# A change to a kernel

A Trainium2 kernel in raw Bass. Each change is traced through the code before it is run; then its result is given, and at the end why.

## The inputs

From the reference program:

~~~python
kernel_name = 'mk_xattn_ffn_d1_seqx_r4_7411a9'
~~~

The reference program's inputs, by name, type and shape:

~~~text
x: float32 [2, 512, 256]
ctx_1024: float32 [2, 1024, 256]
L0_xattn_cos: float32 [1024, 32]
L0_xattn_sin: float32 [1024, 32]
L0_xattn_ln_lat_g: float32 [256]
L0_xattn_ln_lat_b: float32 [256]
L0_xattn_ln_ctx_g: float32 [256]
L0_xattn_ln_ctx_b: float32 [256]
L0_xattn_Wq: float32 [256, 1024]
L0_xattn_Wkv: float32 [256, 2048]
L0_xattn_Wo: float32 [1024, 256]
L0_xattn_bo: float32 [256]
L0_ffn_wg: float32 [256, 8]
L0_ffn_W: float32 [8, 256, 256]
L0_ffn_b: float32 [8, 256]
~~~

## The kernel

This version passes the check below. Parts that the changes do not touch are left out, as marked.

~~~python
import concourse.bass as bass
from concourse import mybir
from concourse.alu_op_type import AluOpType as ALU
from contextlib import ExitStack
import math
FP32 = mybir.dt.float32
FP32R = mybir.dt.float32r
BF16 = mybir.dt.bfloat16
ACT = mybir.ActivationFunctionType
AX = mybir.AxisListType
PART = 128
BANK = 512
HEADS, DHEAD = 16, 64
EPS = 1e-5
CLIP = 11.0
SCALE = DHEAD ** -0.5
E_MIN, E_MAX = math.exp(-CLIP), math.exp(CLIP)
def xattn_moe_kernel(nc, x, ctx_1024, cos, sin, lat_g, lat_b, ctx_g, ctx_b, Wq, Wkv, Wo, bo, wg, W, b, out):
    BATCH, N, DIM = x.shape
    S = ctx_1024.shape[1]
    E = wg.shape[1]
    INNER = HEADS * DHEAD
    KT = DIM // PART
    NT = BATCH * N // PART
    NTB = N // PART
    ST = S // PART
    STA = BATCH * ST
    PAIRS = HEADS // 2
    PW = 2 * DHEAD
    PIECES = ST // 2
    CAP = BATCH * N // E
    assert BATCH == 2 and N == BANK and PW == PART and DIM == 256 and ST == 8
    x_v = x.rearrange("b (t p) d -> p (b t) d", p=PART)
    out_v = out.rearrange("b (t p) d -> p (b t) d", p=PART)
    ctx_v = ctx_1024.rearrange("b (t p) d -> p (b t) d", p=PART)
# ... lines 36 to 43 left out
    with es:
        def sb(name, shape, dt=FP32):
            return es.enter_context(nc.sbuf_tensor(name, shape, dt))
        def over(name, shape, place):
            return nc.alloc_sbuf_tensor_at(name, shape, FP32, offset=place)
        def sem(name):
            return es.enter_context(nc.semaphore(name))
        x_sb = sb("x_sb", [PART, NT, DIM])
        ctx_space = -(-nc.sbuf_base // 32) * 32
        ctxT_h = sb("ctxT_h", [PART, KT, STA * PART], FP32R)
        ctxT_l = sb("ctxT_l", [PART, KT, STA * PART], FP32R)
        x_space = -(-nc.sbuf_base // 32) * 32
        xT_h = sb("xT_h", [PART, KT, BATCH * N], FP32R)
        xT_l = sb("xT_l", [PART, KT, BATCH * N], FP32R)
# ... lines 58 to 62 left out
        P_SLOTS = 4
# ... lines 64 to 66 left out
        sinT = sb("sinT", [PART, ST, 2, 2, DHEAD // 2])
# ... lines 68 to 74 left out
        k_rot = sb("k_rot", [PART, 2, 2 * PW])
        k_nat = sb("k_nat", [PART, 2, 4, 2, DHEAD], FP32R)
# ... lines 77 to 85 left out
        lng = sb("lng", [PART, 4, KT])
        bo_b = sb("bo_b", [PART, DIM])
        wg_sb = sb("wg_sb", [PART, KT, E])
        b_sb = sb("b_sb", [E, DIM])
        GR = STA + NT
        bn = sb("bn", [PART, GR, 6])
        mv = sb("mv", [PART, GR, 2])
        var = sb("var", [PART, GR])
        std = sb("std", [PART, GR])
# ... lines 95 to 112 left out
        ctx_n = attn_T[:, 0:4, :].rearrange("p a (t d) -> p (a t) d", d=DIM)
        x_n = probs[:, :, :, :].rearrange("p a h (t d) -> p (a h t) d", d=DIM)[:, 0:NT, :]
        full = psum_acc[:, :, :].rearrange("p b (c n) -> p (b c) n", n=BANK)
        WT = over("WT", [PART, KT, E, DIM], ctx_space)
# ... lines 117 to 123 left out
        psum = es.enter_context(nc.psum_tensor("psum", [PART, 8, BANK], FP32))
        scores = [psum[:, 0:2, :], psum[:, 2:4, :]]
        PROJ = (4, 5)
        o_ps = psum[:, 6, :]
        den_ps = psum[:, 7, :]
        scratch = nc.dram_tensor("rden_scratch", [BATCH, 2 * N], FP32, kind="Internal").ap()
        x_loaded, ctx_loaded, consts_loaded = sem("x_loaded"), sem("ctx_loaded"), sem("consts_loaded")
        cs_loaded, tail_loaded, consts_made = sem("cs_loaded"), sem("tail_loaded"), sem("consts_made")
        dve_step = sem("dve_step")
        pool_step = sem("pool_step")
        var_ready, std_ready = sem("var_ready"), sem("std_ready")
        ctx_normed, x_normed = sem("ctx_normed"), sem("x_normed")
        turned, turned_high, turned_low = sem("turned"), sem("turned_high"), sem("turned_low")
        w_turned, w_copied = sem("w_turned"), sem("w_copied")
        w_loaded, w_high, w_split = sem("w_loaded"), sem("w_high"), sem("w_split")
        kv_done, kt_done, q_done = sem("kv_done"), sem("kt_done"), sem("q_done")
        v_copied, kt_copied, q_copied, q_split = sem("v_copied"), sem("kt_copied"), sem("q_copied"), sem("q_split")
        rope_terms, rope_sums, k_ready = sem("rope_terms"), sem("rope_sums"), sem("k_ready")
        s_done, exp_done, clipped, summed = sem("s_done"), sem("exp_done"), sem("clipped"), sem("summed")
        av_done, o_copied, den_done, den_copied = sem("av_done"), sem("o_copied"), sem("den_done"), sem("den_copied")
        den_turned, rden_made, rden_stored = sem("den_turned"), sem("rden_made"), sem("rden_stored")
# ... lines 145 to 151 left out
        ffn_done, ffn_added, out_stored = sem("ffn_done"), sem("ffn_added"), sem("out_stored")
        UNITS = 2 * PAIRS
        last_unit = UNITS - 1
        TURNS = 4 * BATCH * KT // 2 + BATCH * KT
        CTX_TURNS = BATCH * KT * (ST // 4)
        def above_zero(value):
            return not isinstance(value, int) or value > 0
        def turn_group(g):
            if g < CTX_TURNS:
                t4, k = divmod(g, KT)
                cols = slice(4 * t4 * PART, (4 * t4 + 4) * PART)
                return ctx_n, 4 * t4, k, ctxT_h[:, k, cols], ctxT_l[:, k, cols], 2
            t4, k = divmod(g - CTX_TURNS, KT)
            cols = slice(4 * t4 * PART, (4 * t4 + 4) * PART)
            return x_n, 4 * t4, k, xT_h[:, k, cols], xT_l[:, k, cols], 0
        def kv_bank(p):
            return 0 if p == 0 else 1
        block = es.enter_context(nc.Block())
        @block.sync
        def _(sp):
            sp.dma_start(x_sb[:, :, :], x_v).then_inc(x_loaded, 16)
            for h in range(4):
                sp.dma_start(ctx_n[:, 4 * h:4 * h + 4, :], ctx_v[:, 4 * h:4 * h + 4, :]).then_inc(ctx_loaded, 16)
            def count(value):
                return value if isinstance(value, int) else sp.snap(sp.to_reg(value))
            sp.dma_start(w_raw[:, :, 0, :], Wq_v[:, :, 0:PW]).then_inc(w_loaded, 16)
            for c in range(2):
                sp.dma_start(w_raw[:, :, 1 + c, :], Wkv_v[:, :, c, 0:PW]).then_inc(w_loaded, 16)
            for h in range(2):
                sp.dma_start(cosT[:, :, h, 0, :], cos_v).then_inc(cs_loaded, 16)
                sp.dma_start(cosT[:, :, h, 1, :], cos_v).then_inc(cs_loaded, 16)
                sp.dma_start(sinT[:, :, h, 0, :], sin_v).then_inc(cs_loaded, 16)
                sp.dma_start(sinT[:, :, h, 1, :], sin_v).then_inc(cs_loaded, 16)
            sp.dma_start(wo_sb[:, :, :], Wo_v).then_inc(tail_loaded, 16)
            sp.dma_start(wg_sb[:, :, :], wg_v).then_inc(tail_loaded, 16)
            sp.dma_start(b_sb[:, :], b).then_inc(tail_loaded, 16)
            def sum_counts(u):
                return count(u - 1), count(u + 1), count(16 * (u + 1))
            def spread_sums(counts, b_):
                before, done, stored = counts
                sp.wait_ge(den_copied, done)
                for h in range(2):
                    sp.dma_start(den_t[64 * h:64 * h + 64, b_, :], den_sb[32 * h:32 * h + 1, b_, :]).then_inc(den_turned, 16)
                sp.wait_ge(rden_made, done)
                sp.dma_start(scratch[b_, :].rearrange("(p c) -> p c", c=8), rden_t[:, b_, :]).then_inc(rden_stored, 16)
                sp.wait_ge(rden_stored, stored)
                if above_zero(before):
                    sp.wait_ge(heads_normed, before)
                for h in range(2):
                    sp.dma_start(rden_b[64 * h:64 * h + 64, b_, :],
                                 scratch[b_:b_ + 1, h * N:(h + 1) * N].broadcast_to([64, N])).then_inc(rden_spread, 16)
            def iteration(i, first=False):
                if not first:
                    sums_1 = sum_counts(2 * i - 1)
                sums_0 = sum_counts(2 * i)
                if not first:
                    spread_sums(sums_1, 1)
                spread_sums(sums_0, 0)
            iteration(0, first=True)
            with sp.Fori(1, PAIRS - 1) as i:
                iteration(i)
            spread_sums(sum_counts(last_unit - 2), 1)
            sp.wait_ge(kv_done, PIECES * UNITS)
            sp.dma_start(W_nat[:, :, :], W_v).then_inc(tail_loaded, 16)
            spread_sums(sum_counts(last_unit - 1), 0)
            spread_sums(sum_counts(last_unit), 1)
            for g in range(BATCH):
                sp.wait_ge(ffn_added, (g + 1) * NTB * E)
                sp.dma_start(out_v[:, g * NTB:(g + 1) * NTB, :], acc[:, g * NTB:(g + 1) * NTB, :]).then_inc(out_stored, 16)
            sp.wait_ge(out_stored, 16 * BATCH)
        @block.gpsimd
        def _(pool):
            steps = [0]
            def then(ins):
                steps[0] += 1
                ins.then_inc(pool_step, 1)
                pool.wait_ge(pool_step, steps[0])
            then(nc.gpsimd.memset(ident[:, :], 0.0))
            nc.gpsimd.affine_select(out=ident[:, :], in_=ident[:, :], compare_op=ALU.not_equal, fill=1.0, base=0,
                                    pattern=[[-1, PART]], channel_multiplier=1).then_inc(consts_made, 1)
            nc.gpsimd.memset(ones[:, :], 1.0).then_inc(consts_made, 1)
            with nc.allow_non_contiguous_dma(reason="256 values each"):
                for n, v in enumerate((lat_g, lat_b, ctx_g, ctx_b)):
                    pool.dma_start(lng[:, n, :], v.rearrange("(k p) -> p k", p=PART)).then_inc(consts_loaded, 16)
            pool.dma_start(bo_b[:, :], bo.rearrange("(o n) -> o n", o=1).broadcast_to([PART, DIM])).then_inc(consts_loaded, 16)
            one = ones[:, 0:1].unsqueeze(2).unsqueeze(3)
            def split_pair(i):
                pool.wait_ge(w_loaded, 48 * (i + 1))
                if above_zero(4 * i):
                    pool.wait_ge(q_done, 4 * i)
                raw_q = w_raw[:, :, 0, :].rearrange("p k (h d) -> p k h d", h=2)
                nc.gpsimd.tensor_tensor(wkv_h[:, :, :, :], w_raw[:, :, 1:3, :], one.broadcast_to([PART, KT, 2, PW]),
                                        ALU.mult).then_inc(w_high, 1)
                for c in range(2):
                    nc.gpsimd.tensor_copy(wq_h[:, :, :, c, :], raw_q).then_inc(w_high, 1)
                pool.wait_ge(w_high, 3 * (i + 1))
                nc.gpsimd.tensor_tensor(wkv_l[:, :, :, :], w_raw[:, :, 1:3, :], wkv_h[:, :, :, :].bitcast(FP32),
                                        ALU.subtract).then_inc(w_split, 1)
                for c in range(2):
                    nc.gpsimd.tensor_tensor(wq_l[:, :, :, c, :], raw_q, wq_h[:, :, :, c, :].bitcast(FP32),
                                            ALU.subtract).then_inc(w_split, 1)
            pool.wait_ge(consts_made, 2)
            split_pair(0)
            nc.gpsimd.memset(ones_b[:, :], 1.0).then_inc(consts_made, 1)
            then(nc.gpsimd.memset(upper_b[:, :], 0.0))
            nc.gpsimd.affine_select(out=upper_b[:, :], in_=upper_b[:, :], compare_op=ALU.is_ge, fill=1.0, base=0,
                                    pattern=[[-1, PART]], channel_multiplier=1).then_inc(consts_made, 1)
            for e in range(E):
                last = nc.gpsimd.memset(rank_w[:, e:e + 1], float(E - e))
            last.then_inc(consts_made, 1)
            pool.wait_ge(x_normed, 2)
            pool.wait_ge(consts_loaded, 80)
            for t in range(NT):
                last = nc.gpsimd.tensor_tensor(x_sb[:, t, :], x_sb[:, t, :], bo_b[:, :], ALU.add)
            last.then_inc(bias_added, 1)
            split_pair(1)
            with pool.Fori(2, PAIRS) as i:
                split_pair(i)
        @block.scalar
        def _(act):
            act.wait_ge(var_ready, 1)
            nc.scalar.activation(std[:, :], var[:, :], ACT.Sqrt).then_inc(std_ready, 1)
            act.wait_ge(var_ready, 2)
            nc.scalar.activation(std[:, 0:NT], var[:, 0:NT], ACT.Sqrt).then_inc(std_ready, 1)
            act.wait_ge(consts_loaded, 80)
            for g in range(TURNS):
                _, _, k, high, _, c = turn_group(g)
                act.wait_ge(turned, g + 1)
                if g >= 4:
                    act.wait_ge(turned_low, g - 3)
                for dst in (full[:, g % 4, :], high):
                    nc.scalar.activation(dst, psum[:, g % 8, :], ACT.Identity, scale=lng[:, c, k:k + 1],
                                         bias=lng[:, c + 1, k:k + 1]).then_inc(turned_high, 1)
            def copy_w(g):
                ep, k = divmod(g, KT)
                act.wait_ge(w_turned, g + 1)
                nc.scalar.copy(WT[:, k, 2 * ep:2 * ep + 2, :],
                               psum[:, PROJ[g % 2], :].rearrange("p (e f) -> p e f", e=2)).then_inc(w_copied, 1)
            def copy_v(w, bw, p):
                act.wait_ge(kv_done, PIECES * w + p + 1)
                nc.scalar.copy(v_sb[:, bw, 2 * p:2 * p + 2, :],
                               psum[:, PROJ[kv_bank(p)], 2 * PW:4 * PW].rearrange("p (t n) -> p t n", t=2)).then_inc(v_copied, 1)
            def copy_kt(w, bw, p):
                act.wait_ge(kt_done, PIECES * w + p + 1)
                nc.scalar.copy(k_stack[:, bw, :, 2 * p * PART:(2 * p + 2) * PART],
                               psum[:, PROJ[0], :].rearrange("p (h s) -> p h s", h=2)).then_inc(kt_copied, 1)
            def copy_q(w, bw, h):
                act.wait_ge(q_done, 2 * w + h + 1)
                nc.scalar.copy(q_high[:, bw, h, :], psum[:, PROJ[1], :]).then_inc(q_copied, 1)
            def copy_o(u, b_):
                act.wait_ge(av_done, ST * (u + 1))
                if above_zero(u - 1):
                    act.wait_ge(heads_normed, u - 1)
                nc.scalar.copy(o_raw[:, b_, :], o_ps).then_inc(o_copied, 1)
            def copy_den(u, b_):
                act.wait_ge(den_done, u + 1)
                if above_zero(u - 1):
                    act.wait_ge(den_turned, 32 * (u - 1))
                nc.scalar.copy(den_sb[:, b_, :], den_ps[0:64, :]).then_inc(den_copied, 1)
            def load_pair(i):
                cols = bass.ds(i * PW, PW)
                act.wait_ge(w_split, 3 * i)
                act.dma_start(w_raw[:, :, 0, :], Wq_v[:, :, cols]).then_inc(w_loaded, 16)
                for c in range(2):
                    act.dma_start(w_raw[:, :, 1 + c, :], Wkv_v[:, :, c, cols]).then_inc(w_loaded, 16)
            def unit(u, b_, before=True, after=True, load=None):
                w, bw = u + 1, 1 - b_
                for j in range(ST):
                    if j == 1 and load is not None:
                        load_pair(load)
                    c = ST * u + j
                    act.wait_ge(s_done, c + 1)
                    if above_zero(c - P_SLOTS + 1):
                        act.wait_ge(av_done, c - P_SLOTS + 1)
                        jp = (j - P_SLOTS) % ST
                        act.wait_ge(summed, (ST - 1) * (u if j >= P_SLOTS else u - 1) + max(jp, 1))
                    nc.scalar.activation(probs[:, j % P_SLOTS, :, :], scores[j % 2], ACT.Exp, scale=SCALE).then_inc(exp_done, 1)
                    if before and j == 0:
                        copy_o(u - 1, bw)
                    if before and j == 1:
                        copy_den(u - 1, bw)
                    if after:
                        if j < PIECES:
                            copy_v(w, bw, j)
                        if 2 <= j < 2 + PIECES:
                            copy_kt(w, bw, j - 2)
                        if 4 <= j < 6:
                            copy_q(w, bw, j - 4)
                    else:
                        copy_w(j)
            for p in range(PIECES):
                copy_v(0, 0, p)
                copy_kt(0, 0, p)
            for h in range(2):
                copy_q(0, 0, h)
            unit(0, 0, before=False, load=1)
            unit(1, 1)
            with act.Fori(1, PAIRS - 1) as i:
# ... lines 350 to 354 left out
            copy_den(last_unit, 1)
            for g in range(BATCH):
                ts = slice(g * NTB, (g + 1) * NTB)
                act.wait_ge(var_ready, 3 + g)
                nc.scalar.activation(std[:, ts], var[:, ts], ACT.Sqrt).then_inc(std_ready, 1)
                for k in range(KT):
                    act.wait_ge(x1_turned, KT * g + k + 1)
                    nc.scalar.copy(x_1T[:, k, g * N:(g + 1) * N], psum[:, 6 + k, :]).then_inc(x1T_copied, 1)
                act.wait_ge(shifted_made, g + 1)
                nc.scalar.activation(expd[:, ts, :], shifted[:, ts, :], ACT.Exp).then_inc(expd_made, 1)
                act.wait_ge(weight_turned, g + 1)
                nc.scalar.copy(weight_T[:, g * N:(g + 1) * N], psum[0:E, 4, :]).then_inc(weightT_copied, 1)
        @block.vector
        def _(dve):
            steps = [0]
            def then(ins):
                steps[0] += 1
                ins.then_inc(dve_step, 1)
                dve.wait_ge(dve_step, steps[0])
            def inverse_std(sl, ready):
                dve.wait_ge(std_ready, ready)
                then(nc.vector.reciprocal(rs_a[:, sl], std[:, sl]))
                then(nc.vector.tensor_tensor(rs_b[:, sl], rs_a[:, sl], rs_a[:, sl], ALU.mult))
                then(nc.vector.tensor_tensor(rs_b[:, sl], rs_b[:, sl], var[:, sl], ALU.mult))
                then(nc.vector.tensor_scalar(rs_b[:, sl], rs_b[:, sl], -0.5, 1.5, ALU.mult, ALU.add))
                then(nc.vector.tensor_tensor(rstd[:, sl], rs_a[:, sl], rs_b[:, sl], ALU.mult))
            def stats(tiles, at):
                for t in range(tiles.shape[1]):
                    last = nc.vector.bn_stats(bn[:, at + t, :], tiles[:, t, :])
                then(last)
                for t in range(tiles.shape[1]):
                    last = nc.vector.bn_aggr(mv[:, at + t, :], bn[:, at + t, :])
                then(last)
            def add_eps(sl):
                nc.vector.tensor_scalar(var[:, sl], mv[:, sl, 1], EPS, None, ALU.add).then_inc(var_ready, 1)
            def normalise(dst, src, t, at):
                return nc.vector.tensor_scalar(dst[:, t, :], src[:, t, :], mv[:, at + t, 0:1], rstd[:, at + t:at + t + 1],
                                               ALU.subtract, ALU.mult)
            dve.wait_ge(x_loaded, 16)
            stats(x_sb, 0)
            dve.wait_ge(ctx_loaded, 64)
            stats(ctx_n, NT)
            add_eps(slice(0, GR))
            inverse_std(slice(0, GR), 1)
            for t in range(NT):
                last = normalise(x_n, x_sb, t, 0)
            then(last)
            stats(x_n, 0)
            add_eps(slice(0, NT))
            for t in range(STA):
                normalise(ctx_n, ctx_n, t, NT).then_inc(ctx_normed, 1)
            inverse_std(slice(0, NT), 2)
            for t in range(NT):
                last = normalise(x_n, x_n, t, 0)
            last.then_inc(x_normed, 2)
            dve.wait_ge(cs_loaded, 128)
            then(nc.vector.tensor_scalar(sinT[:, :, :, 0, :], sinT[:, :, :, 0, :], -1.0, None, ALU.mult))
            for g in range(TURNS):
                _, _, _, high, low, _ = turn_group(g)
                dve.wait_ge(turned_high, 2 * (g + 1))
                nc.vector.tensor_tensor(low, full[:, g % 4, :], high.bitcast(FP32), ALU.subtract).then_inc(turned_low, 1)
            def rope(w, p):
                t = PIECES * w + p
                src = psum[:, PROJ[kv_bank(p)], 0:2 * PW].rearrange("p (a f c) -> p a f c", f=2, c=DHEAD // 2)
                cosv = cosT[:, 2 * p:2 * p + 2, :, :, :].rearrange("p t h f c -> p (t h) f c")
                sinv = sinT[:, 2 * p:2 * p + 2, :, :, :].rearrange("p t h f c -> p (t h) f c")
                a, bb, kr = rope_a[:, p % 2, :], rope_b[:, p % 2, :], k_rot[:, p % 2, :]
                a4 = a.rearrange("p (a f c) -> p a f c", f=2, c=DHEAD // 2)
                b4 = bb.rearrange("p (a f c) -> p a f c", f=2, c=DHEAD // 2)
                dve.wait_ge(v_copied, t + 1)
                nc.vector.tensor_tensor(a4, src, cosv, ALU.mult).then_inc(rope_terms, 1)
                nc.vector.tensor_tensor(b4, src[:, :, ::-1, :], sinv, ALU.mult).then_inc(rope_terms, 1)
                dve.wait_ge(rope_terms, 2 * (t + 1))
                if above_zero(t - 1):
                    dve.wait_ge(kt_done, t - 1)
                high = k_nat[:, p % 2, :, 0, :]
                nc.vector.tensor_tensor(high, a.rearrange("p (a d) -> p a d", a=4), bb.rearrange("p (a d) -> p a d", a=4),
                                        ALU.add).then_inc(rope_sums, 1)
                nc.vector.tensor_tensor(kr, a, bb, ALU.add).then_inc(rope_sums, 1)
                dve.wait_ge(rope_sums, 2 * (t + 1))
                nc.vector.tensor_tensor(k_nat[:, p % 2, :, 1, :], kr.rearrange("p (a d) -> p a d", a=4), high.bitcast(FP32),
                                        ALU.subtract).then_inc(k_ready, 1)
            def split_q(w, bw, h):
                dve.wait_ge(q_copied, 2 * w + h + 1)
                nc.vector.tensor_tensor(q_low[:, bw, h, :], psum[:, PROJ[1], :], q_high[:, bw, h, :].bitcast(FP32),
                                        ALU.subtract).then_inc(q_split, 1)
            def invert_sums(u, b_):
                dve.wait_ge(den_turned, 32 * (u + 1))
                if above_zero(u - 1):
                    dve.wait_ge(rden_stored, 16 * (u - 1))
                nc.vector.reciprocal(rden_t[:, b_, :], den_t[:, b_, :]).then_inc(rden_made, 1)
            def norm_heads(i, u, b_):
                dve.wait_ge(rden_spread, 32 * (u + 1))
                dve.wait_ge(o_copied, u + 1)
                dst = attn_T[:, bass.ds(i, 1), b_ * N:(b_ + 1) * N].rearrange("p o n -> p (o n)")
                nc.vector.tensor_tensor(dst, o_raw[:, b_, :], rden_b[:, b_, :], ALU.mult).then_inc(heads_normed, 1)
            def unit(i, u, b_, before=1, after=True):
                w, bw = u + 1, 1 - b_
                for j in range(ST):
                    c = ST * u + j
                    chunk = probs[:, j % P_SLOTS, :, :].rearrange("p h n -> p (h n)")
                    dve.wait_ge(exp_done, c + 1)
                    nc.vector.tensor_scalar(chunk, chunk, E_MIN, E_MAX, ALU.max, ALU.min).then_inc(clipped, 1)
                    if j >= 1:
                        dve.wait_ge(clipped, c + 1)
                        if j == 1 and before >= 2:
                            dve.wait_ge(den_done, u - 1)
                        if j >= 2:
                            dve.wait_ge(summed, (ST - 1) * u + j - 1)
                        prev = probs[:, 0, :, :].rearrange("p h n -> p (h n)") if j == 1 else psum_acc[:, b_, :]
                        nc.vector.tensor_tensor(psum_acc[:, b_, :], prev, chunk, ALU.add).then_inc(summed, 1)
                    if j == 1 and before >= 2:
                        norm_heads(i - 1, u - 2, b_)
                    if after and j < PIECES:
                        rope(w, j)
                    if j == 4 and before >= 1:
                        invert_sums(u - 1, bw)
                    if after and 4 <= j < 6:
                        split_q(w, bw, j - 4)
            for p in range(PIECES):
                rope(0, p)
            for h in range(2):
                split_q(0, 0, h)
            unit(0, 0, 0, before=0)
            unit(0, 1, 1, before=1)
            with dve.Fori(1, PAIRS - 1) as i:
# ... lines 481 to 487 left out
            for g in range(BATCH):
# ... lines 489 to 491 left out
                for n, t in enumerate(tiles):
# ... lines 493 to 495 left out
                    last.then_inc(x1_made, 1)
                dve.wait_ge(x1_made, (g + 1) * NTB)
                stats(x_1[:, ts, :], g * NTB)
                add_eps(ts)
                inverse_std(ts, 3 + g)
                for t in tiles:
                    normalise(x_1n, x_1, t, 0).then_inc(x1n_made, 1)
                dve.wait_ge(logits_done, g + 1)
                then(nc.vector.tensor_copy(logit[:, ts, :], psum[:, 4, 0:NTB * E].rearrange("p (t e) -> p t e", e=E)))
                then(nc.vector.reduce_max(lmax[:, ts], logit[:, ts, :], AX.X))
                nc.vector.tensor_tensor(shifted[:, ts, :], logit[:, ts, :], lmax[:, ts].unsqueeze(2).broadcast_to([PART, NTB, E]),
                                        ALU.subtract).then_inc(shifted_made, 1)
                dve.wait_ge(shifted_made, g + 1)
                then(nc.vector.scalar_tensor_tensor(out=first[:, ts, :], in0=shifted[:, ts, :], scalar=0.0,
# ... lines 510 to 512 left out
                then(nc.vector.tensor_tensor(mask[:, ts, :], first[:, ts, :], fmax[:, ts].unsqueeze(2).broadcast_to([PART, NTB, E]),
                                             ALU.is_equal))
                nc.vector.tensor_copy(mask_b[:, ts, :], mask[:, ts, :]).then_inc(mask_made, 1)
                dve.wait_ge(expd_made, g + 1)
                then(nc.vector.reduce_sum(esum[:, ts], expd[:, ts, :], AX.X))
# ... lines 518 to 522 left out
                nc.vector.tensor_tensor(weight[:, ts, :], weight[:, ts, :], gate[:, ts].unsqueeze(2).broadcast_to([PART, NTB, E]),
                                        ALU.mult).then_inc(weight_made, 1)
                dve.wait_ge(weight_made, g + 1)
                for n, t in enumerate(tiles):
# ... lines 527 to 529 left out
                    for e in range(E):
# ... lines 531 to 533 left out
                        nc.vector.scalar_tensor_tensor(out=acc[:, t, :], in0=psum[:, e // 2, (e % 2) * DIM:(e % 2 + 1) * DIM],
                                                       scalar=weight[:, t, e:e + 1], in1=acc[:, t, :],
                                                       op0=ALU.mult, op1=ALU.add).then_inc(ffn_added, 1)
        @block.tensor
        def _(pe):
            pe.wait_ge(consts_made, 2)
            for g in range(TURNS):
                src, t0, k, _, _, _ = turn_group(g)
                if g >= 8:
                    pe.wait_ge(turned_high, 2 * (g - 7))
                if g < CTX_TURNS:
                    pe.wait_ge(ctx_normed, t0 + 4)
                else:
                    pe.wait_ge(x_normed, 2)
                for n in range(4):
                    last = nc.tensor.transpose(psum[:, g % 8, n * PART:(n + 1) * PART],
                                               src[:, t0 + n, k * PART:(k + 1) * PART], ident[:, :])
                last.then_inc(turned, 1)
            pe.wait_ge(turned_high, 2 * TURNS)
            pe.wait_ge(turned_low, TURNS)
            def project_kv(i, w, bw, p):
                if p == 0:
                    pe.wait_ge(w_split, 3 * (i + 1))
                    if above_zero(PIECES * w):
                        pe.wait_ge(kt_copied, PIECES * w)
                elif p == 1:
                    if above_zero(2 * w):
                        pe.wait_ge(q_split, 2 * w)
                else:
                    pe.wait_ge(rope_terms, 2 * (PIECES * w + p))
                bank = psum[:, PROJ[kv_bank(p)], :].rearrange("p (c t n) -> p c t n", c=2, t=2)
                for t in range(2):
                    cols = slice((bw * ST + 2 * p + t) * PART, (bw * ST + 2 * p + t + 1) * PART)
                    terms = [(a, w_) for k in range(KT) for a, w_ in
                             ((ctxT_h[:, k, cols], wkv_h[:, k, :, :]), (ctxT_h[:, k, cols], wkv_l[:, k, :, :]),
                              (ctxT_l[:, k, cols], wkv_h[:, k, :, :]))]
                    for n, (a, w_) in enumerate(terms):
                        last = nc.tensor.matmul(bank[:, :, t, :], a, w_, start=(n == 0), stop=(n == len(terms) - 1))
                last.then_inc(kv_done, 1)
            def turn_keys(w, p):
                pe.wait_ge(k_ready, PIECES * w + p + 1)
                if p > 0:
                    pe.wait_ge(kt_copied, PIECES * w + p)
                for h in range(2):
                    for t in range(2):
                        last = nc.tensor.transpose(psum[:, PROJ[0], (2 * h + t) * PART:(2 * h + t + 1) * PART],
                                                   k_nat[:, p % 2, 2 * t + h, :, :].rearrange("p a d -> p (a d)").bitcast(FP32),
                                                   ident[:, :])
                last.then_inc(kt_done, 1)
# ... lines 583 to 607 left out
            def weigh_values(u, b_, j):
                if j == 0:
                    pe.wait_ge(v_copied, PIECES * (u + 1))
                    if above_zero(u):
                        pe.wait_ge(o_copied, u)
                pe.wait_ge(clipped, ST * u + j + 1)
                for h in range(2):
                    last = nc.tensor.matmul(o_ps[64 * h:64 * h + 64, :], v_sb[:, b_, j, h * DHEAD:(h + 1) * DHEAD],
                                            probs[:, j % P_SLOTS, h, :], start=(j == 0), stop=(j == ST - 1))
                last.then_inc(av_done, 1)
            def sum_probs(u, b_):
                pe.wait_ge(summed, (ST - 1) * (u + 1))
                if above_zero(u):
                    pe.wait_ge(den_copied, u)
                for h in range(2):
                    last = nc.tensor.matmul(den_ps[32 * h:32 * h + 32, :], ones[:, :], psum_acc[:, b_, h * N:(h + 1) * N],
                                            start=True, stop=True)
                last.then_inc(den_done, 1)
            def turn_w(g):
                ep, k = divmod(g, KT)
                if g >= 2:
                    pe.wait_ge(w_copied, g - 1)
                for n in range(4):
                    last = nc.tensor.transpose(psum[:, PROJ[g % 2], n * PART:(n + 1) * PART],
                                               W_nat[:, 4 * ep + n, k * PART:(k + 1) * PART], ident[:, :])
                last.then_inc(w_turned, 1)
            def unit(i, u, b_, before=True, after=True):
                w, bw, iw = u + 1, 1 - b_, i + b_
                for j in range(ST):
                    if j < ST - 1:
                        score(u, b_, j + 1)
                    elif after:
                        score(w, bw, 0)
                    if before and j == 1:
                        sum_probs(u - 1, bw)
                    if after:
                        if 2 <= j < 2 + PIECES:
                            turn_keys(w, j - 2)
                        if j < PIECES:
                            project_kv(iw, w, bw, j)
                        if 4 <= j < 6:
                            project_q(w, bw, j - 4)
                    else:
                        if j == 0:
                            pe.wait_ge(tail_loaded, 64)
                        turn_w(j)
                    weigh_values(u, b_, j)
            project_kv(0, 0, 0, 0)
            project_kv(0, 0, 0, 1)
            for p in range(2, PIECES):
                turn_keys(0, p - 2)
                project_kv(0, 0, 0, p)
            for h in range(2):
                turn_keys(0, h + 2)
                project_q(0, 0, h)
            score(0, 0, 0)
            unit(0, 0, 0, before=False)
            unit(0, 1, 1)
            with pe.Fori(1, PAIRS - 1) as i:
                unit(i, 2 * i, 0)
                unit(i, 2 * i + 1, 1)
            unit(PAIRS - 1, last_unit - 1, 0)
            unit(PAIRS - 1, last_unit, 1, after=False)
            sum_probs(last_unit, 1)
            for g in range(BATCH):
                ts = slice(g * NTB, (g + 1) * NTB)
                tiles = range(g * NTB, (g + 1) * NTB)
                pe.wait_ge(heads_normed, last_unit + g)
                if g == 0:
                    pe.wait_ge(w_copied, E)
                else:
                    pe.wait_ge(weightT_copied, g)
                for n, t in enumerate(tiles):
# ... lines 681 to 684 left out
                    last.then_inc(wo_done, 1)
                pe.wait_ge(x1n_made, (g + 1) * NTB)
                if g:
                    pe.wait_ge(ffn_added, g * NTB * E)
                for k in range(KT):
                    for n, t in enumerate(tiles):
# ... lines 691 to 726 left out
_INS = ['x', 'ctx_1024', 'L0_xattn_cos', 'L0_xattn_sin', 'L0_xattn_ln_lat_g', 'L0_xattn_ln_lat_b', 'L0_xattn_ln_ctx_g',
        'L0_xattn_ln_ctx_b', 'L0_xattn_Wq', 'L0_xattn_Wkv', 'L0_xattn_Wo', 'L0_xattn_bo', 'L0_ffn_wg', 'L0_ffn_W', 'L0_ffn_b']
_OUTS = [((2, 512, 256), 'float32')]
def kernel(**inputs):
# ... lines 731 to 736 left out
    for name in _INS:
        a = _np.ascontiguousarray(inputs[name])
        arrays[f"in_{name}_dram"] = a
        args.append(nc.dram_tensor(f"in_{name}_dram", a.shape, _mybir.dt.from_np(a.dtype), kind="ExternalInput").ap())
    for i, (shape, dtype) in enumerate(_OUTS):
        dt = _mybir.dt.from_np(_np.dtype(dtype))
        args.append(nc.dram_tensor(f"out_{i}_dram", shape, dt, kind="ExternalOutput").ap())
# ... lines 744 to 747 left out
~~~

## The check

Each version is built for the chip and then run in the instruction-level simulator with its race detector on. The run must end, and the outputs must be finite and agree with the reference within bounds. A version can fail by a data race, a semaphore race, a deadlock, NaN or inf, wrong values, a read of memory that it has not written, or a refusal by the build. The simulator fills memory that was never written with NaN and refuses most reads of bytes that still belong to an earlier tile. The race detector takes semaphore waits and drains, with what follows from them, as order. Queue order serves between TensorE's matmuls and transposes, except in the row-tile case below; on another engine it does not order a compute instruction's write after an earlier compute instruction's read, whatever the distance. It also counts as data races, when nothing orders them, two engines on one PSUM bank and 32-partition quadrant, reads included; two matmuls from different row tiles of one tiling mode into one bank and quadrant; and two Pool instructions in which different Q7 cores both read or both write the same 16 partitions, the cores being counted from each operand's start partition. A wait on an engine's compute instruction covers its earlier compute instructions. Most reads of SBUF or PSUM bytes last written under another tensor's name are refused, padding included.

## Change 1, to the kernel above

~~~diff
--- before.py
+++ after.py
@@ -87,7 +87,7 @@
         bo_b = sb("bo_b", [PART, DIM])
         wg_sb = sb("wg_sb", [PART, KT, E])
         b_sb = sb("b_sb", [E, DIM])
-        GR = STA + NT
+        GR = NTB + ST
         bn = sb("bn", [PART, GR, 6])
         mv = sb("mv", [PART, GR, 2])
         var = sb("var", [PART, GR])
@@ -133,12 +133,12 @@
         pool_step = sem("pool_step")
         var_ready, std_ready = sem("var_ready"), sem("std_ready")
         ctx_normed, x_normed = sem("ctx_normed"), sem("x_normed")
-        turned, turned_high, turned_low = sem("turned"), sem("turned_high"), sem("turned_low")
+        turned, turned_full, turned_high, turned_low = sem("turned"), sem("turned_full"), sem("turned_high"), sem("turned_low")
         w_turned, w_copied = sem("w_turned"), sem("w_copied")
         w_loaded, w_high, w_split = sem("w_loaded"), sem("w_high"), sem("w_split")
         kv_done, kt_done, q_done = sem("kv_done"), sem("kt_done"), sem("q_done")
         v_copied, kt_copied, q_copied, q_split = sem("v_copied"), sem("kt_copied"), sem("q_copied"), sem("q_split")
-        rope_terms, rope_sums, k_ready = sem("rope_terms"), sem("rope_sums"), sem("k_ready")
+        rope_terms, k_summed, k_high, k_ready = sem("rope_terms"), sem("k_summed"), sem("k_high"), sem("k_ready")
         s_done, exp_done, clipped, summed = sem("s_done"), sem("exp_done"), sem("clipped"), sem("summed")
         av_done, o_copied, den_done, den_copied = sem("av_done"), sem("o_copied"), sem("den_done"), sem("den_copied")
         den_turned, rden_made, rden_stored = sem("den_turned"), sem("rden_made"), sem("rden_stored")
@@ -152,26 +152,28 @@
         ffn_done, ffn_added, out_stored = sem("ffn_done"), sem("ffn_added"), sem("out_stored")
         UNITS = 2 * PAIRS
         last_unit = UNITS - 1
-        TURNS = 4 * BATCH * KT // 2 + BATCH * KT
-        CTX_TURNS = BATCH * KT * (ST // 4)
+        TURNS = KT * (ST // 4 + 1)
+        TURN_BANKS = (0, 1, 2, 3, 6, 7)
         def above_zero(value):
             return not isinstance(value, int) or value > 0
-        def turn_group(g):
-            if g < CTX_TURNS:
-                t4, k = divmod(g, KT)
-                cols = slice(4 * t4 * PART, (4 * t4 + 4) * PART)
-                return ctx_n, 4 * t4, k, ctxT_h[:, k, cols], ctxT_l[:, k, cols], 2
-            t4, k = divmod(g - CTX_TURNS, KT)
-            cols = slice(4 * t4 * PART, (4 * t4 + 4) * PART)
-            return x_n, 4 * t4, k, xT_h[:, k, cols], xT_l[:, k, cols], 0
+        def turn_group(half, g):
+            t4, k = divmod(g, KT)
+            if t4 < ST // 4:
+                t0 = half * ST + 4 * t4
+                cols = slice(t0 * PART, (t0 + 4) * PART)
+                return ctx_n, t0, k, ctxT_h[:, k, cols], ctxT_l[:, k, cols], 2
+            t0 = half * NTB
+            cols = slice(t0 * PART, (t0 + 4) * PART)
+            return x_n, t0, k, xT_h[:, k, cols], xT_l[:, k, cols], 0
         def kv_bank(p):
             return 0 if p == 0 else 1
         block = es.enter_context(nc.Block())
         @block.sync
         def _(sp):
-            sp.dma_start(x_sb[:, :, :], x_v).then_inc(x_loaded, 16)
-            for h in range(4):
-                sp.dma_start(ctx_n[:, 4 * h:4 * h + 4, :], ctx_v[:, 4 * h:4 * h + 4, :]).then_inc(ctx_loaded, 16)
+            for half in range(BATCH):
+                sp.dma_start(x_sb[:, half * NTB:(half + 1) * NTB, :], x_v[:, half * NTB:(half + 1) * NTB, :]).then_inc(x_loaded, 16)
+                for h in range(2 * half, 2 * half + 2):
+                    sp.dma_start(ctx_n[:, 4 * h:4 * h + 4, :], ctx_v[:, 4 * h:4 * h + 4, :]).then_inc(ctx_loaded, 16)
             def count(value):
                 return value if isinstance(value, int) else sp.snap(sp.to_reg(value))
             sp.dma_start(w_raw[:, :, 0, :], Wq_v[:, :, 0:PW]).then_inc(w_loaded, 16)
@@ -251,6 +253,17 @@
                     nc.gpsimd.tensor_tensor(wq_l[:, :, :, c, :], raw_q, wq_h[:, :, :, c, :].bitcast(FP32),
                                             ALU.subtract).then_inc(w_split, 1)
             pool.wait_ge(consts_made, 2)
+            def low_keys(w, p):
+                t = PIECES * w + p
+                pool.wait_ge(k_high, t + 1)
+                nc.gpsimd.tensor_tensor(k_nat[:, p % 2, :, 1, :], k_rot[:, p % 2, :].rearrange("p (a d) -> p a d", a=4),
+                                        k_nat[:, p % 2, :, 0, :].bitcast(FP32), ALU.subtract).then_inc(k_ready, 1)
+            def iteration(i):
+                for p in range(PIECES):
+                    low_keys(2 * i + 1, p)
+                split_pair(i + 1)
+                for p in range(PIECES):
+                    low_keys(2 * i + 2, p)
             split_pair(0)
             nc.gpsimd.memset(ones_b[:, :], 1.0).then_inc(consts_made, 1)
             then(nc.gpsimd.memset(upper_b[:, :], 0.0))
@@ -259,29 +272,31 @@
             for e in range(E):
                 last = nc.gpsimd.memset(rank_w[:, e:e + 1], float(E - e))
             last.then_inc(consts_made, 1)
-            pool.wait_ge(x_normed, 2)
+            for p in range(PIECES):
+                low_keys(0, p)
+            pool.wait_ge(x_normed, 2 * BATCH)
             pool.wait_ge(consts_loaded, 80)
             for t in range(NT):
                 last = nc.gpsimd.tensor_tensor(x_sb[:, t, :], x_sb[:, t, :], bo_b[:, :], ALU.add)
             last.then_inc(bias_added, 1)
-            split_pair(1)
-            with pool.Fori(2, PAIRS) as i:
-                split_pair(i)
+            iteration(0)
+            with pool.Fori(1, PAIRS - 1) as i:
+                iteration(i)
+            for p in range(PIECES):
+                low_keys(last_unit, p)
         @block.scalar
         def _(act):
-            act.wait_ge(var_ready, 1)
-            nc.scalar.activation(std[:, :], var[:, :], ACT.Sqrt).then_inc(std_ready, 1)
-            act.wait_ge(var_ready, 2)
-            nc.scalar.activation(std[:, 0:NT], var[:, 0:NT], ACT.Sqrt).then_inc(std_ready, 1)
-            act.wait_ge(consts_loaded, 80)
-            for g in range(TURNS):
-                _, _, k, high, _, c = turn_group(g)
-                act.wait_ge(turned, g + 1)
-                if g >= 4:
-                    act.wait_ge(turned_low, g - 3)
-                for dst in (full[:, g % 4, :], high):
-                    nc.scalar.activation(dst, psum[:, g % 8, :], ACT.Identity, scale=lng[:, c, k:k + 1],
-                                         bias=lng[:, c + 1, k:k + 1]).then_inc(turned_high, 1)
+            def inverse_roots(n, sl):
+                act.wait_ge(var_ready, n)
+                nc.scalar.activation(std[:, sl], var[:, sl], ACT.Sqrt).then_inc(std_ready, 1)
+            def scale_turned(half, g):
+                _, _, k, _, _, c = turn_group(half, g)
+                n = half * TURNS + g
+                act.wait_ge(turned, n + 1)
+                if n >= 4:
+                    act.wait_ge(turned_low, n - 3)
+                nc.scalar.activation(full[:, n % 4, :], psum[:, TURN_BANKS[g], :], ACT.Identity, scale=lng[:, c, k:k + 1],
+                                     bias=lng[:, c + 1, k:k + 1]).then_inc(turned_full, 1)
             def copy_w(g):
                 ep, k = divmod(g, KT)
                 act.wait_ge(w_turned, g + 1)
@@ -291,6 +306,12 @@
                 act.wait_ge(kv_done, PIECES * w + p + 1)
                 nc.scalar.copy(v_sb[:, bw, 2 * p:2 * p + 2, :],
                                psum[:, PROJ[kv_bank(p)], 2 * PW:4 * PW].rearrange("p (t n) -> p t n", t=2)).then_inc(v_copied, 1)
+            def high_keys(w, p):
+                t = PIECES * w + p
+                act.wait_ge(k_summed, t + 1)
+                if above_zero(t - 1):
+                    act.wait_ge(kt_done, t - 1)
+                nc.scalar.copy(k_nat[:, p % 2, :, 0, :], k_rot[:, p % 2, :].rearrange("p (a d) -> p a d", a=4)).then_inc(k_high, 1)
             def copy_kt(w, bw, p):
                 act.wait_ge(kt_done, PIECES * w + p + 1)
                 nc.scalar.copy(k_stack[:, bw, :, 2 * p * PART:(2 * p + 2) * PART],
@@ -326,11 +347,13 @@
                         jp = (j - P_SLOTS) % ST
                         act.wait_ge(summed, (ST - 1) * (u if j >= P_SLOTS else u - 1) + max(jp, 1))
                     nc.scalar.activation(probs[:, j % P_SLOTS, :, :], scores[j % 2], ACT.Exp, scale=SCALE).then_inc(exp_done, 1)
-                    if before and j == 0:
+                    if before and j == 1:
                         copy_o(u - 1, bw)
-                    if before and j == 1:
+                    if before and j == 2:
                         copy_den(u - 1, bw)
                     if after:
+                        if 1 <= j < 1 + PIECES:
+                            high_keys(w, j - 1)
                         if j < PIECES:
                             copy_v(w, bw, j)
                         if 2 <= j < 2 + PIECES:
@@ -339,11 +362,27 @@
                             copy_q(w, bw, j - 4)
                     else:
                         copy_w(j)
-            for p in range(PIECES):
+            inverse_roots(1, slice(0, GR))
+            inverse_roots(2, slice(0, NTB))
+            act.wait_ge(consts_loaded, 80)
+            for g in range(TURNS):
+                scale_turned(0, g)
+            inverse_roots(3, slice(0, GR))
+            copy_v(0, 0, 0)
+            copy_v(0, 0, 1)
+            high_keys(0, 0)
+            inverse_roots(4, slice(0, NTB))
+            for p in range(2, PIECES):
+                copy_kt(0, 0, p - 2)
+                high_keys(0, p - 1)
                 copy_v(0, 0, p)
-                copy_kt(0, 0, p)
-            for h in range(2):
-                copy_q(0, 0, h)
+            high_keys(0, PIECES - 1)
+            copy_kt(0, 0, 2)
+            copy_q(0, 0, 0)
+            copy_kt(0, 0, 3)
+            copy_q(0, 0, 1)
+            for g in range(TURNS):
+                scale_turned(1, g)
             unit(0, 0, before=False, load=1)
             unit(1, 1)
             with act.Fori(1, PAIRS - 1) as i:
@@ -355,7 +394,7 @@
             copy_den(last_unit, 1)
             for g in range(BATCH):
                 ts = slice(g * NTB, (g + 1) * NTB)
-                act.wait_ge(var_ready, 3 + g)
+                act.wait_ge(var_ready, 5 + g)
                 nc.scalar.activation(std[:, ts], var[:, ts], ACT.Sqrt).then_inc(std_ready, 1)
                 for k in range(KT):
                     act.wait_ge(x1_turned, KT * g + k + 1)
@@ -390,29 +429,34 @@
             def normalise(dst, src, t, at):
                 return nc.vector.tensor_scalar(dst[:, t, :], src[:, t, :], mv[:, at + t, 0:1], rstd[:, at + t:at + t + 1],
                                                ALU.subtract, ALU.mult)
-            dve.wait_ge(x_loaded, 16)
-            stats(x_sb, 0)
-            dve.wait_ge(ctx_loaded, 64)
-            stats(ctx_n, NT)
-            add_eps(slice(0, GR))
-            inverse_std(slice(0, GR), 1)
-            for t in range(NT):
-                last = normalise(x_n, x_sb, t, 0)
-            then(last)
-            stats(x_n, 0)
-            add_eps(slice(0, NT))
-            for t in range(STA):
-                normalise(ctx_n, ctx_n, t, NT).then_inc(ctx_normed, 1)
-            inverse_std(slice(0, NT), 2)
-            for t in range(NT):
-                last = normalise(x_n, x_n, t, 0)
-            last.then_inc(x_normed, 2)
-            dve.wait_ge(cs_loaded, 128)
-            then(nc.vector.tensor_scalar(sinT[:, :, :, 0, :], sinT[:, :, :, 0, :], -1.0, None, ALU.mult))
-            for g in range(TURNS):
-                _, _, _, high, low, _ = turn_group(g)
-                dve.wait_ge(turned_high, 2 * (g + 1))
-                nc.vector.tensor_tensor(low, full[:, g % 4, :], high.bitcast(FP32), ALU.subtract).then_inc(turned_low, 1)
+            def x_stats(half):
+                dve.wait_ge(x_loaded, 16 * (half + 1))
+                stats(x_sb[:, half * NTB:(half + 1) * NTB, :], 0)
+            def ctx_stats(half):
+                dve.wait_ge(ctx_loaded, 32 * (half + 1))
+                stats(ctx_n[:, half * ST:(half + 1) * ST, :], NTB)
+                add_eps(slice(0, GR))
+            def normalise_rows(half):
+                x0, c0 = half * NTB, half * ST
+                inverse_std(slice(0, GR), 2 * half + 1)
+                for t in range(NTB):
+                    last = normalise(x_n, x_sb, x0 + t, -x0)
+                then(last)
+                for t in range(ST):
+                    normalise(ctx_n, ctx_n, c0 + t, NTB - c0).then_inc(ctx_normed, 1)
+                stats(x_n[:, x0:x0 + NTB, :], 0)
+                add_eps(slice(0, NTB))
+                inverse_std(slice(0, NTB), 2 * half + 2)
+                for t in range(NTB):
+                    last = normalise(x_n, x_n, x0 + t, -x0)
+                last.then_inc(x_normed, 2)
+            def split_turned(half, g):
+                _, _, _, high, low, _ = turn_group(half, g)
+                n = half * TURNS + g
+                dve.wait_ge(turned_full, n + 1)
+                nc.vector.tensor_copy(high, full[:, n % 4, :]).then_inc(turned_high, 1)
+                dve.wait_ge(turned_high, n + 1)
+                nc.vector.tensor_tensor(low, full[:, n % 4, :], high.bitcast(FP32), ALU.subtract).then_inc(turned_low, 1)
             def rope(w, p):
                 t = PIECES * w + p
                 src = psum[:, PROJ[kv_bank(p)], 0:2 * PW].rearrange("p (a f c) -> p a f c", f=2, c=DHEAD // 2)
@@ -426,14 +470,8 @@
                 nc.vector.tensor_tensor(b4, src[:, :, ::-1, :], sinv, ALU.mult).then_inc(rope_terms, 1)
                 dve.wait_ge(rope_terms, 2 * (t + 1))
                 if above_zero(t - 1):
-                    dve.wait_ge(kt_done, t - 1)
-                high = k_nat[:, p % 2, :, 0, :]
-                nc.vector.tensor_tensor(high, a.rearrange("p (a d) -> p a d", a=4), bb.rearrange("p (a d) -> p a d", a=4),
-                                        ALU.add).then_inc(rope_sums, 1)
-                nc.vector.tensor_tensor(kr, a, bb, ALU.add).then_inc(rope_sums, 1)
-                dve.wait_ge(rope_sums, 2 * (t + 1))
-                nc.vector.tensor_tensor(k_nat[:, p % 2, :, 1, :], kr.rearrange("p (a d) -> p a d", a=4), high.bitcast(FP32),
-                                        ALU.subtract).then_inc(k_ready, 1)
+                    dve.wait_ge(k_ready, t - 1)
+                nc.vector.tensor_tensor(kr, a, bb, ALU.add).then_inc(k_summed, 1)
             def split_q(w, bw, h):
                 dve.wait_ge(q_copied, 2 * w + h + 1)
                 nc.vector.tensor_tensor(q_low[:, bw, h, :], psum[:, PROJ[1], :], q_high[:, bw, h, :].bitcast(FP32),
@@ -471,10 +509,24 @@
                         invert_sums(u - 1, bw)
                     if after and 4 <= j < 6:
                         split_q(w, bw, j - 4)
-            for p in range(PIECES):
-                rope(0, p)
-            for h in range(2):
-                split_q(0, 0, h)
+            x_stats(0)
+            ctx_stats(0)
+            normalise_rows(0)
+            for g in range(TURNS):
+                split_turned(0, g)
+            dve.wait_ge(cs_loaded, 128)
+            then(nc.vector.tensor_scalar(sinT[:, :, :, 0, :], sinT[:, :, :, 0, :], -1.0, None, ALU.mult))
+            x_stats(1)
+            ctx_stats(1)
+            rope(0, 0)
+            rope(0, 1)
+            normalise_rows(1)
+            rope(0, 2)
+            rope(0, 3)
+            split_q(0, 0, 0)
+            split_q(0, 0, 1)
+            for g in range(TURNS):
+                split_turned(1, g)
             unit(0, 0, 0, before=0)
             unit(0, 1, 1, before=1)
             with dve.Fori(1, PAIRS - 1) as i:
@@ -497,7 +549,7 @@
                 dve.wait_ge(x1_made, (g + 1) * NTB)
                 stats(x_1[:, ts, :], g * NTB)
                 add_eps(ts)
-                inverse_std(ts, 3 + g)
+                inverse_std(ts, 5 + g)
                 for t in tiles:
                     normalise(x_1n, x_1, t, 0).then_inc(x1n_made, 1)
                 dve.wait_ge(logits_done, g + 1)
@@ -536,21 +588,18 @@
                                                        op0=ALU.mult, op1=ALU.add).then_inc(ffn_added, 1)
         @block.tensor
         def _(pe):
-            pe.wait_ge(consts_made, 2)
-            for g in range(TURNS):
-                src, t0, k, _, _, _ = turn_group(g)
-                if g >= 8:
-                    pe.wait_ge(turned_high, 2 * (g - 7))
-                if g < CTX_TURNS:
+            def turn_rows(half, g):
+                src, t0, k, _, _, _ = turn_group(half, g)
+                if src is ctx_n:
                     pe.wait_ge(ctx_normed, t0 + 4)
                 else:
-                    pe.wait_ge(x_normed, 2)
+                    pe.wait_ge(x_normed, 2 * (half + 1))
+                if half:
+                    pe.wait_ge(turned_full, g + 1)
                 for n in range(4):
-                    last = nc.tensor.transpose(psum[:, g % 8, n * PART:(n + 1) * PART],
+                    last = nc.tensor.transpose(psum[:, TURN_BANKS[g], n * PART:(n + 1) * PART],
                                                src[:, t0 + n, k * PART:(k + 1) * PART], ident[:, :])
                 last.then_inc(turned, 1)
-            pe.wait_ge(turned_high, 2 * TURNS)
-            pe.wait_ge(turned_low, TURNS)
             def project_kv(i, w, bw, p):
                 if p == 0:
                     pe.wait_ge(w_split, 3 * (i + 1))
@@ -651,7 +700,14 @@
                         if j == 0:
                             pe.wait_ge(tail_loaded, 64)
                         turn_w(j)
-                    weigh_values(u, b_, j)
+                    if j >= 1:
+                        weigh_values(u, b_, j - 1)
+                    elif before:
+                        weigh_values(u - 1, bw, ST - 1)
+            pe.wait_ge(consts_made, 2)
+            for g in range(TURNS):
+                turn_rows(0, g)
+            pe.wait_ge(turned_low, TURNS)
             project_kv(0, 0, 0, 0)
             project_kv(0, 0, 0, 1)
             for p in range(2, PIECES):
@@ -660,6 +716,9 @@
             for h in range(2):
                 turn_keys(0, h + 2)
                 project_q(0, 0, h)
+            for g in range(TURNS):
+                turn_rows(1, g)
+            pe.wait_ge(turned_low, 2 * TURNS)
             score(0, 0, 0)
             unit(0, 0, 0, before=False)
             unit(0, 1, 1)
@@ -668,6 +727,7 @@
                 unit(i, 2 * i + 1, 1)
             unit(PAIRS - 1, last_unit - 1, 0)
             unit(PAIRS - 1, last_unit, 1, after=False)
+            weigh_values(last_unit, 1, ST - 1)
             sum_probs(last_unit, 1)
             for g in range(BATCH):
                 ts = slice(g * NTB, (g + 1) * NTB)
~~~

### Trace

1. Hunks in order.
- `GR = NTB + ST`: 24 becomes 12; bn, mv, var, std shrink.
- Semaphores: `turned_full`, `k_summed` and `k_high` are added; `rope_sums` goes.
- `TURNS` = 2*(2+1) = 6 per half; `TURN_BANKS` is (0,1,2,3,6,7); `turn_group(half, g)`.
- Sync: x arrives in two DMAs on `x_loaded`, interleaved with the four ctx DMAs on `ctx_loaded`.
- Pool: `low_keys` writes the low half of k_nat; a new `iteration` surrounds `split_pair`; the bias add waits for `x_normed` 4.
- Scalar: `inverse_roots`, `scale_turned` (writes full only), `high_keys`; copy_o moves to j=1 and copy_den to j=2; new prologue; `var_ready` 5+g.
- Vector: stats and normalisation by half; `split_turned` makes high and low; rope ends at k_rot; new prologue.
- Tensor: `turn_rows`; `weigh_values` one step later; second half of turns after project_q.

2. Reuse of the small statistics tiles. Does half 1 overwrite mv or var while half 0 still needs them? The last half-0 readers of mv and rstd are the x_n normalises. The later `then(...)` on sinT waits for a later Vector instruction, which covers them. var[0:4] is read by the second Sqrt, and `inverse_std(..., 2)` waited for std_ready 2. std is rewritten only after var_ready 3, which follows the then'd reciprocal. The counts are 1, 2, 3, 4, and then 5+g in the tail, so they agree. Indices: `-x0` with t=4 gives mv 0, and NTB-c0 with c0=8, t=8 gives 4. All are in range.

3. Turns. Half 0 takes ctx t0 = 0,0,4,4, then x 0,0, waiting for ctx_normed 4, 8 and x_normed 2. Half 1 waits for 12, 16 and 4. ctx_normed reaches 8 and 16, so this fits. Bank reuse in half 1 waits for `turned_full` g+1, the Scalar read of the same bank. `full` slot n%4 is rewritten after turned_low n-3, which is split n-4. `turned_high` n+1 orders the copy before the subtract. The operands are SBUF and full-partition on Vector, which is legal.

4. Prologue deadlock? Scalar after the half-0 turns needs var_ready 3; Vector gives it in ctx_stats(1) before rope(0,0). copy_v 0 and 1 need kv_done 2, with no Vector dependency. high_keys(0,0) needs k_summed 1, from rope(0,0). inverse_roots(4) needs the add_eps in normalise_rows(1), which needs std_ready 3, already made. rope(0,2) needs v_copied 3 and k_ready 1; copy_v(0,0,2) needs kv_done 3, and project_kv p=2 needs rope_terms 4. turn_keys(0,0) needs k_ready 1 from Pool. Everything advances, and the q copies follow.

5. Is rope_a[p%2] overwritten while an earlier add reads it, now that the rope_sums wait is gone? Rope t-1 waits for rope_terms 2t, whose increments come from multiplies issued after the add of t-2. A wait covers earlier instructions, so that is ordered. k_rot is rewritten after k_ready t-1, which implies both readers of t-2 are done. k_nat high is written after kt_done t-1; low follows k_high t+1.

6. Steady state, unit 3 (w=4). Scalar j=1: exp, copy_o(2) needs av_done 24, given by the delayed `weigh_values(u - 1, bw, ST - 1)` at Tensor j=0. Tensor j=1 weighs value 0 after o_copied 3, and that copy depends only on av_done and heads_normed 2; norm_heads(1) is reached at Vector j=1 after exp. high_keys(4,0) has rope from Vector j=0. turn_keys(4,0) at j=2 needs k_high 17 from Scalar j=1. No cycle shows.

7. Delayed weighing and storage. Probs slot c%4 is rewritten after av_done c-3; that weigh is issued at Tensor step c-3. v_sb[bw, 6:8] is rewritten by copy_v piece 3 after kv_done for that piece, issued after the old last weigh. The final weigh precedes `sum_probs(last_unit, 1)`. Pool's `iteration` 0..6 gives keys 1..14 and pairs 1..7; the last call gives 15. split_pair(i+1) needs q_done 4(i+1), reached in unit 2i, before project_kv of w=2i+2. The bodies of project_q, score and Scalar's Fori are partly left out.

8. The input loads. The sync queue issues, with no wait between, `x_sb[:, 0:4, :]` with x_loaded += 16, ctx h=0 and h=1, then `x_sb[:, 4:8, :]` with x_loaded += 16, ctx h=2 and h=3. Vector waits `dve.wait_ge(x_loaded, 16 * (half + 1))`, so for half 0 it waits for 16 out of a possible 32. Can another increment meet it? A page of the Trainium skill, "DMA: Bandwidth & Descriptors", says each of up to 16 engines posts its own +1, completion is not FIFO per issuing engine, and two in-flight DMAs sharing a semaphore can pass a wait before the first has landed. For instance 12 increments from the first plus 4 from the second make 16 with four engines' rows missing. Nothing holds back the second DMA.

9. The same for `dve.wait_ge(ctx_loaded, 32 * (half + 1))`: the half-0 wait is for 32 while four DMAs, 64 in all, are outstanding. The old code waited for 16 with one x DMA and for 64 with all four ctx DMAs, so each wait was for the full total. Does any other wait of the old code accept a partial total of unordered DMAs? w_loaded 48 precedes load_pair, which waits for w_split; tail_loaded 64, cs_loaded 128 and consts_loaded 80 are totals. rden_spread 32(u+1) seems partial, but the spread of u+1 needs rden_made u+2, and in the printed units that reciprocal follows norm_heads(u) on Vector. So the partial waits are new.

10. Weighing. Steps 2 to 7 close; steps 8 and 9 do not. The first wait on x_loaded, at Vector's very first instruction, can be met by increments of either x DMA. That holds by the structure of the program rather than by a rare schedule, and the partial ctx_loaded wait follows at once. The stale read it allows is the same fault seen as data, but the ambiguous wait is what is met first. The forecast is a semaphore race.

Verdict before the run: it fails with a semaphore race (chance of passing: 8 in 100).

### Result

The version failed with a semaphore race.

~~~text
SemaphoreRace: DVE (I-974) waits for semaphore $100 x_loaded >= 16, which can be met by SP (I-59) (incremented it to 16) and also by SP (I-62) (incremented it to 32): on hardware the wait may pass after either.
~~~

## Trying a fix

Step 8 found it: SP's I-59 and I-62 are the two x loads, and DVE's I-974 waits for x_loaded >= 16 of 32. Step 9 is the same slip, ctx_loaded 32 of 64. Each half needs its own semaphores, awaited for their full totals; this keeps both halves' loads in flight.

~~~diff
--- before.py
+++ after.py
@@ -128,5 +128,7 @@
         den_ps = psum[:, 7, :]
         scratch = nc.dram_tensor("rden_scratch", [BATCH, 2 * N], FP32, kind="Internal").ap()
-        x_loaded, ctx_loaded, consts_loaded = sem("x_loaded"), sem("ctx_loaded"), sem("consts_loaded")
+        x_loaded = [sem(f"x_loaded_{half}") for half in range(BATCH)]
+        ctx_loaded = [sem(f"ctx_loaded_{half}") for half in range(BATCH)]
+        consts_loaded = sem("consts_loaded")
         cs_loaded, tail_loaded, consts_made = sem("cs_loaded"), sem("tail_loaded"), sem("consts_made")
         dve_step = sem("dve_step")
@@ -172,7 +174,7 @@
         def _(sp):
             for half in range(BATCH):
-                sp.dma_start(x_sb[:, half * NTB:(half + 1) * NTB, :], x_v[:, half * NTB:(half + 1) * NTB, :]).then_inc(x_loaded, 16)
+                sp.dma_start(x_sb[:, half * NTB:(half + 1) * NTB, :], x_v[:, half * NTB:(half + 1) * NTB, :]).then_inc(x_loaded[half], 16)
                 for h in range(2 * half, 2 * half + 2):
-                    sp.dma_start(ctx_n[:, 4 * h:4 * h + 4, :], ctx_v[:, 4 * h:4 * h + 4, :]).then_inc(ctx_loaded, 16)
+                    sp.dma_start(ctx_n[:, 4 * h:4 * h + 4, :], ctx_v[:, 4 * h:4 * h + 4, :]).then_inc(ctx_loaded[half], 16)
             def count(value):
                 return value if isinstance(value, int) else sp.snap(sp.to_reg(value))
@@ -431,8 +433,8 @@
                                                ALU.subtract, ALU.mult)
             def x_stats(half):
-                dve.wait_ge(x_loaded, 16 * (half + 1))
+                dve.wait_ge(x_loaded[half], 16)
                 stats(x_sb[:, half * NTB:(half + 1) * NTB, :], 0)
             def ctx_stats(half):
-                dve.wait_ge(ctx_loaded, 32 * (half + 1))
+                dve.wait_ge(ctx_loaded[half], 32)
                 stats(ctx_n[:, half * ST:(half + 1) * ST, :], NTB)
                 add_eps(slice(0, GR))
~~~

Each x semaphore now receives only one DMA's 16, and each ctx semaphore the 32 of its two DMAs, so every wait asks for the whole total and no other increment can meet it. Two more semaphores are used, and no SBUF space. The rest of the prologue and the delayed weighing traced as ordered and free of cycles. The remaining risk is a second fault that the early stop hid, likely near a left-out line. Chance of passing: 80 in 100.

The patched version passed the check.

The run confirms that the patched version passes the check; it was not run on a chip. The patch cures the fault, since each x and ctx wait now takes the whole total of its own semaphore. It gives up no overlap and no part of the change, only two further semaphores. The run did not test the x and ctx hunks apart, so it does not prove either alone. The printed lines show no other place to mend.

## Why change 1 failed

The DMA page of the Trainium skill gives the deciding rule: the engines of a DMA finish independently, so a count that two DMAs in flight share is complete for neither until it reaches the total of both. Being issued in order from one queue does not help.

Before the change, one x DMA and a wait for all four ctx DMAs protected these lines. The two ctx DMAs of one half may still share a semaphore, because the wait takes their whole total.

A chip would be exposed too: the page records stale partitions on trn2 with a shared semaphore.

The trace in hindsight. The forecast was right. Step 8 decided it, and step 9 found the ctx twin, which the patched version no longer has.

Step 6 is false in "that copy depends only on av_done and heads_normed 2; norm_heads(1) is reached at Vector j=1". `copy_o(2)` waits for `heads_normed` 1, which `norm_heads` for unit 0 raises in unit 2. The conclusion of no cycle stands.

Step 4 is too strong in "with no Vector dependency". Tensor reaches `project_kv(0, 0, 0, 0)` only after `pe.wait_ge(turned_low, TURNS)`, which Vector raises in `split_turned`. Vector issues those splits before the `add_eps` that gives `var_ready` 3, so the prologue still advances.

Steps 6 and 7 touch loops, `score` and `project_q` that are partly left out. The patched version keeps the prologue, the delayed weighing and the split over Pool and Scalar, so the check accepts those closings.

To carry over. When one load is cut into several DMAs so that work can start early, compare each wait with everything that may be in flight on its semaphore. A wait for part of that total names no particular DMA when the DMAs are unordered, even when all come from one queue.
